# A change to a kernel

A Trainium2 kernel in raw Bass for eight cores. Each change is traced through the code before it is run; then its result is given, and at the end why.

## The inputs

From the reference program:

~~~python
kernel_name = 'mk_recurrent_d1_jaxref_r4_e6d03b'
_drawn_inputs = setup_inputs
def setup_inputs(seed: int=0):
    np.random.seed(seed)
    _w = jnp.asarray
    def _L0_attn_setup():
        import jax, jax.numpy as jnp
        import numpy as np
        B, S, D = (8, 512, 256)
        key = jax.random.key(seed)
        k1, k2, k3, k4 = jax.random.split(key, 4)
        x = jax.random.normal(k1, (B, S, D), dtype=jnp.float32)
        W0 = jax.random.normal(k2, (D, D), dtype=jnp.float32) / jnp.sqrt(jnp.float32(D))
        Wkv = jax.random.normal(k3, (2 * D, D), dtype=jnp.float32) / jnp.sqrt(jnp.float32(D))
        bkv = jax.random.normal(k4, (2 * D,), dtype=jnp.float32) * 0.01
        eta = jnp.float32(0.1)
        return {'x': x, 'W0': W0, 'Wkv': Wkv, 'bkv': bkv, 'eta': eta}
    _L0_attn_in = _L0_attn_setup()
    def _L0_ffn_setup():
        import jax, jax.numpy as jnp
        import numpy as np
        HIDDEN = 256
        NUM_EXPERTS = 16
        TOP_K = 6
        EPS = 1e-10
        key = jax.random.key(seed)
        k1, k2, k3, k4 = jax.random.split(key, 4)
        tokens = jax.random.normal(k1, (4, 512, HIDDEN), dtype=jnp.float32)
        bound = 1.0 / np.sqrt(HIDDEN)
        router_w = jax.random.uniform(k2, (NUM_EXPERTS, HIDDEN), jnp.float32, -bound, bound)
        router_b = jax.random.uniform(k3, (NUM_EXPERTS,), jnp.float32, -bound, bound)
        expert_w = jax.random.normal(k4, (NUM_EXPERTS, HIDDEN, HIDDEN), dtype=jnp.float32) / np.sqrt(HIDDEN)
        return {'tokens': tokens, 'router_w': router_w, 'router_b': router_b, 'expert_w': expert_w}
    _L0_ffn_in = _L0_ffn_setup()
    _d = {'L0_attn_x': _L0_attn_in['x'], 'L0_attn_W0': _L0_attn_in['W0'], 'L0_attn_Wkv': _L0_attn_in['Wkv'], 'L0_attn_bkv': _L0_attn_in['bkv'], 'L0_attn_eta': _L0_attn_in['eta'], 'L0_ffn_router_w': _L0_ffn_in['router_w'], 'L0_ffn_router_b': _L0_ffn_in['router_b'], 'L0_ffn_expert_w': _L0_ffn_in['expert_w']}
    _x0 = _d['L0_attn_x']
    _d['L0_attn_x'] = jax.random.normal(jax.random.fold_in(jax.random.key(seed), 1), (8, 1024, 256), dtype=_x0.dtype)
    del _x0
    return _d
def setup_inputs(seed=0):
    import zlib
    import numpy as np
    out = dict(_drawn_inputs(seed))
    spreads = {}
    factors = {'L0_attn_bkv': 200.0}
    for name, (base, spread) in spreads.items():
        noise = np.random.default_rng([zlib.crc32(name.encode()), seed]).standard_normal(out[name].shape)
        drawn = base * np.exp(spread * noise) if base else spread * noise
        out[name] = jnp.asarray(drawn.astype(out[name].dtype))
    for name, factor in factors.items():
        out[name] = (out[name] * factor).astype(out[name].dtype)
    return out
~~~

## The kernel

This version passes the check below. Parts that the changes do not touch are left out, as marked.

~~~python
import concourse.bass as bass
from concourse import mybir
from contextlib import ExitStack
FP32 = mybir.dt.float32
FP16 = mybir.dt.float16
INT32 = mybir.dt.int32
ALU = mybir.AluOpType
ACT = mybir.ActivationFunctionType
AX = mybir.AxisListType
P = 128
CORES = 8
BATCH, STEPS, D = 8, 1024, 256
COLS = D // CORES
CHUNKS = STEPS * BATCH // P
CHUNK_STEPS = P // BATCH
HALVES = D // P
EXPERTS, TOP_K = 16, 6
VR = COLS + EXPERTS
LN_EPS, EPS = 1e-5, 1e-10
X_SCALE = 256.0
W_TOP = 16384.0
EXPONENT = 0x7F800000
MAGIC = 0x5F3759DF
LOWEST = -3.4028234663852886e38
GROUP = 4
PAIRS = 48
GROUP_SPANS = [(n, n + GROUP) for n in range(0, PAIRS, GROUP)] + [(n, n + 2) for n in range(PAIRS, CHUNKS, 2)]
GROUPS = len(GROUP_SPANS)
GROUP_OF = [g for g, (a, b) in enumerate(GROUP_SPANS) for _ in range(a, b)]
GROUP_END = [b - 1 for _, b in GROUP_SPANS]
NORM_GROUPS = [(0, 2), (2, 8)] + [(n, n + 8) for n in range(8, CHUNKS, 8)]
NEWTON_STEPS = 3
EARLY_OPS = 3 * NEWTON_STEPS
EARLY_NORMS = 2
NORM_GROUP_OF = [n for n, (a, b) in enumerate(NORM_GROUPS) for _ in range(a, b)]
NORM, TURN, GRAM, SQUARE, PROD4 = 5, 4, 3, 2, 1
EXPERT_ITER = [j + (j < CHUNKS - 1) for j in range(CHUNKS)]
MARKED, CHOSEN, GATES = 1, 2, 3
GATE_ITER = [max(GROUP_END[GROUP_OF[j]] + GATES, j + (GROUP + GATES - 1 if j < PAIRS - GROUP else
                                                      GATES + 2 if j < PAIRS else GATES + 1))
             for j in range(CHUNKS)]
DIRECT = CHUNKS - 2
SUM_ITER = [GATE_ITER[j] + (j < DIRECT) for j in range(CHUNKS)]
SILU_ITER = [SUM_ITER[j] + 1 for j in GROUP_END]
BESIDE = [CHUNKS - 5, CHUNKS - 3]
LAST_ITER = CHUNKS - 1
STATS_ITER = [0 if j < 14 else 1 if j < 16 else j // GROUP * GROUP - 14 + j % GROUP // 2 for j in range(CHUNKS)]
X_RING = 8
Z_RING = 10
S_RING = 6
G_RING = 3
E_BANKS = 2
N2T = P - 16
FULL_M = 72
def program(nc, x_in, state_in, expert_in, bias_in, out):
    ctx = ExitStack()
    with ctx:
        def sb(name, shape, dt=FP32):
            return ctx.enter_context(nc.sbuf_tensor(name, shape, dt))
        def pb(name, shape):
            return ctx.enter_context(nc.psum_tensor(name, shape, FP32))
        def sem(name):
            return ctx.enter_context(nc.semaphore(name))
# ... lines 64 to 80 left out
        power = sb("power", [P, EXPERTS])
        rpower = sb("rpower", [P, EXPERTS])
        w_scale = sb("w_scale", [P, EXPERTS])
        unscale = sb("unscale", [P, EXPERTS])
# ... lines 85 to 118 left out
        rdenom = sb("rdenom", [P, G_RING, GROUP])
        total = sb("total", [P, G_RING, GROUP])
        acc = sb("acc", [P, G_RING, GROUP])
        racc = sb("racc", [P, G_RING, GROUP])
        factor = sb("factor", [P, G_RING, GROUP])
        eps_term = sb("eps_term", [P, CHUNKS])
        gate = sb("gate", [P, CHUNKS, EXPERTS])
        z_raw = sb("z_raw", [P, Z_RING, EXPERTS, COLS])
        prod = sb("prod", [P, 3, EXPERTS, COLS])
        pair = sb("pair", [P, 3, EXPERTS // 2, COLS])
        z_sum = sb("z_sum", [P, CHUNKS, COLS])
        z = sb("z", [P, G_RING, GROUP, COLS])
        y = sb("y", [P, G_RING, GROUP, COLS])
        th = sb("th", [P, G_RING, GROUP, COLS])
        silu2 = sb("silu2", [P, G_RING, GROUP, COLS])
        sg = sb("sg", [P, G_RING, GROUP, COLS])
        result = z_sum
        t_bank = pb("t_bank", [P, HALVES, D])
        gram_bank = pb("gram_bank", [P, 512])
        power_bank = pb("power_bank", [P, 512])
# ... lines 139 to 204 left out
        err_done = sem("err_done")
        err_ready = sem("err_ready")
        grad_done = sem("grad_done")
        state_ready = sem("state_ready")
        experts_done = sem("experts_done")
        experts_ready = sem("experts_ready")
        gated = sem("gated")
        gated_beside = sem("gated_beside")
        paired = sem("paired")
        summed = sem("summed")
        marked = sem("marked")
        shifted_l = sem("shifted_l")
        ex_ready = sem("ex_ready")
        replaced = sem("replaced")
        route = [sem(f"route{n}") for n in range(G_RING)]
        sel_scaled = sem("sel_scaled")
        gate_ready = sem("gate_ready")
        eps_ready = sem("eps_ready")
        z_ready = sem("z_ready")
        last_z_ready = sem("last_z_ready")
        y_ready = sem("y_ready")
        th_ready = sem("th_ready")
        silu_ready = sem("silu_ready")
        sg_ready = sem("sg_ready")
        out_ready = sem("out_ready")
        state = state_vr[:, :, 0:COLS]
        resid, value = rvl[:, :, 0:COLS], rvl[:, :, COLS:2 * COLS]
        logit, marked_logit = rvl[:, :, 2 * COLS:COLS + VR], rvl[:, :, 2 * COLS:]
        ROUTE, GUESS, NEWTON = 9, 5, 4 * NEWTON_STEPS
        def of(g):
            return slice(*GROUP_SPANS[g])
        def size(g):
            return GROUP_SPANS[g][1] - GROUP_SPANS[g][0]
        def end(g):
            return GROUP_SPANS[g][1]
        def chunk(j):
            return 0 <= j < CHUNKS
        G56, G58, G60, G62 = range(GROUPS - 4, GROUPS)
        def gated_by_vector(j):
            return j + 1 - sum(n <= j for n in BESIDE)
        def experts_at(k):
            return [j for j in range(CHUNKS) if EXPERT_ITER[j] == k]
        def group_after(k, lag):
            return [g for g in range(GROUPS) if GROUP_END[g] + lag == k]
        block = ctx.enter_context(nc.Block())
        @block.sync
        def _(sp):
            for n, (a, b) in enumerate(x_parts):
                if n == 1:
                    sp.wait_ge(small_loaded, 32)
                if n == 2:
                    sp.wait_ge(w_loaded, 16)
                sp.dma_start(x_all[:, a:b, :], x_in[:, a:b, :]).then_inc(x_loaded[n], 16)
            for g in range(GROUPS):
                sp.wait_ge(out_ready, g + 1)
                sp.dma_start(out[:, of(g), :], result[:, of(g), :]).then_inc(stored, 16)
            sp.wait_ge(stored, 16 * GROUPS)
        @block.gpsimd
        def _(pool):
            nc.gpsimd.memset(ident[:], 0.0).then_inc(pool_blank, 1)
            nc.gpsimd.memset(masks[:], 1.0).then_inc(pool_blank, 1)
            pool.wait_ge(pool_blank, 2)
            nc.gpsimd.affine_select(out=ident[:], in_=ident[:], compare_op=ALU.not_equal, fill=1.0, base=0,
                                    pattern=[[-1, P]], channel_multiplier=1).then_inc(ident_ready, 1)
# ... lines 269 to 276 left out
            for t in (m2, m4, prod8):
                nc.gpsimd.memset(t[:], 0.0).then_inc(zeros_ready, 1)
            nc.gpsimd.memset(ones[:], 1.0).then_inc(zeros_ready, 1)
            nc.gpsimd.memset(rvl[:, :, COLS + VR:], LOWEST).then_inc(zeros_ready, 1)
            def scaled_weights(h):
                pool.wait_ge(scale_step, 7)
                wide = w_scale[:].unsqueeze(2).broadcast_to([P, EXPERTS, COLS])
                nc.gpsimd.tensor_tensor(w_sq[:, h], w_raw[:, h], wide, ALU.mult).then_inc(w_scaled, 1)
            def low_weights(h):
                pool.wait_ge(w_scaled, h + 1)
                pool.wait_ge(w_high, h + 1)
                nc.gpsimd.tensor_tensor(w_lo[:, h], w_sq[:, h], w_hi[:, h], ALU.subtract).then_inc(w_low, 1)
            def newton_step(n, i):
                c, base = slice(*NORM_GROUPS[n]), NEWTON * (n - EARLY_NORMS) + 4 * i
                up = X_SCALE if i == NEWTON_STEPS - 1 else 1.0
                if i == 0:
                    pool.wait_ge(guess_step, GUESS * (n + 1))
                else:
                    pool.wait_ge(newton, base)
                nc.gpsimd.tensor_tensor(squared[:, i, c], root[i][:, c], root[i][:, c], ALU.mult).then_inc(newton, 1)
                pool.wait_ge(newton, base + 1)
                nc.gpsimd.tensor_tensor(scaled[:, i, c], squared[:, i, c], neg_half_v[:, c],
                                        ALU.mult).then_inc(newton, 1)
                pool.wait_ge(newton, base + 2)
                nc.gpsimd.tensor_scalar(correct[:, i, c], scaled[:, i, c], up, 1.5 * up, ALU.mult,
                                        ALU.add).then_inc(newton, 1)
                pool.wait_ge(newton, base + 3)
                nc.gpsimd.tensor_tensor(root[i + 1][:, c], root[i][:, c], correct[:, i, c],
                                        ALU.mult).then_inc(newton, 1)
                if i == NEWTON_STEPS - 1:
                    pool.wait_ge(newton, base + 4)
                    nc.gpsimd.tensor_tensor(shift[:, c], neg_mean[:, c], rstd[:, c], ALU.mult).then_inc(shift_ready, 1)
            def low_part(j):
                pool.wait_ge(xt_ready, 2 * (j + 1))
                r = j % X_RING
                nc.gpsimd.tensor_tensor(xt_lo[:, r].rearrange("p h t -> p (h t)"), xt[:, r].rearrange("p h t -> p (h t)"),
                                        xt_hi[:, r].rearrange("p h t -> p (h t)"), ALU.subtract).then_inc(lo_ready, 1)
            def first_factor(j):
                pool.wait_ge(m1_ready, j + 1)
                if j >= S_RING:
                    pool.wait_ge(err_done, j - S_RING + 1)
                nc.gpsimd.affine_select(out=s0[:, j % S_RING, :], in_=m1[:, j % 2, 1, :], compare_op=ALU.not_equal,
                                        fill=1.0, base=0, pattern=[[-1, P]],
                                        channel_multiplier=1).then_inc(first_ready, 1)
            def gate_beside(j):
                pool.wait_ge(experts_ready, j + 1)
                pool.wait_ge(gate_ready, GROUP_OF[j] + 1)
                pool.wait_ge(paired, j - 2)
                nc.gpsimd.tensor_tensor(prod[:, j % 3], z_raw[:, j % Z_RING],
                                        gate[:, j, :].unsqueeze(2).broadcast_to([P, EXPERTS, COLS]),
                                        ALU.mult).then_inc(gated_beside, 1)
            def pairs(j):
                if j in BESIDE:
                    pool.wait_ge(gated_beside, BESIDE.index(j) + 1)
                else:
                    pool.wait_ge(gated, gated_by_vector(j))
                if j >= 3:
                    pool.wait_ge(summed, j - 2)
                half = EXPERTS // 2
                nc.gpsimd.tensor_tensor(pair[:, j % 3].rearrange("p e c -> p (e c)"),
                                        prod[:, j % 3, 0:half].rearrange("p e c -> p (e c)"),
                                        prod[:, j % 3, half:].rearrange("p e c -> p (e c)"),
                                        ALU.add).then_inc(paired, 1)
            def shift_logits(g):
                pool.wait_ge(top_ready, end(g))
                if g >= G_RING:
                    pool.wait_ge(ex_ready, g - G_RING + 1)
                nc.gpsimd.tensor_tensor(shift_l[:, g % G_RING, 0:size(g)], logit[:, of(g), :],
                                        top[:, of(g), 0:1].broadcast_to([P, size(g), EXPERTS]),
                                        ALU.subtract).then_inc(shifted_l, 1)
            def unscaled_choice(g):
                pool.wait_ge(route[g % G_RING], ROUTE * (g // G_RING) + 1)
                if g >= G_RING:
                    pool.wait_ge(gate_ready, g - G_RING + 1)
                nc.gpsimd.tensor_tensor(sel_u[:, g % G_RING, 0:size(g)], sel[:, g % G_RING, 0:size(g)],
                                        unscale[:].unsqueeze(1).broadcast_to([P, size(g), EXPERTS]),
                                        ALU.mult).then_inc(sel_scaled, 1)
            def before_silu(g):
                pool.wait_ge(summed, end(g))
                pool.wait_ge(eps_ready, g + 1)
                if g >= G_RING:
                    pool.wait_ge(silu_ready, g - G_RING + 1)
                nc.gpsimd.tensor_tensor(z[:, g % G_RING, 0:size(g)], z_sum[:, of(g), :],
                                        eps_term[:, of(g)].unsqueeze(2).broadcast_to([P, size(g), COLS]),
                                        ALU.add).then_inc(z_ready, 1)
            def readout(g):
                pool.wait_ge(err_ready, end(g))
                if g >= G_RING:
                    pool.wait_ge(sg_ready, g - G_RING + 1)
                nc.gpsimd.tensor_tensor(y[:, g % G_RING, 0:size(g)], err[:, of(g), :], value[:, of(g), :],
                                        ALU.add).then_inc(y_ready, 1)
            def output(g):
                pool.wait_ge(sg_ready, g + 1)
                nc.gpsimd.tensor_tensor(result[:, of(g), :], sg[:, g % G_RING, 0:size(g)], x_all[:, of(g), 0:COLS],
                                        ALU.add).then_inc(out_ready, 1)
            low_part(0)
            low_part(1)
            first_factor(0)
            scaled_weights(0)
            first_factor(1)
            scaled_weights(1)
# ... lines 378 to 383 left out
            for k in range(1, LAST_ITER):
                for g in group_after(k, MARKED):
                    shift_logits(g)
                if chunk(k + SQUARE):
                    first_factor(k + SQUARE)
                for g in group_after(k, CHOSEN):
                    unscaled_choice(g)
                for j in range(DIRECT):
                    if GATE_ITER[j] == k:
                        pairs(j)
                if chunk(k + TURN):
                    low_part(k + TURN)
                for g in range(GROUPS):
                    if SILU_ITER[g] == k:
                        before_silu(g)
                        readout(g)
                for g in range(GROUPS):
                    if SILU_ITER[g] + 1 == k:
                        output(g)
                for n in range(EARLY_NORMS, len(NORM_GROUPS)):
                    for i in range(NEWTON_STEPS):
                        if STATS_ITER[NORM_GROUPS[n][1] - 1] + (i if n > EARLY_NORMS else 1) == k:
                            newton_step(n, i)
            gate_beside(CHUNKS - 5)
            unscaled_choice(G60)
            shift_logits(G62)
            pairs(CHUNKS - 5)
            before_silu(G56)
            readout(G56)
            unscaled_choice(G62)
            pairs(CHUNKS - 4)
            gate_beside(CHUNKS - 3)
            before_silu(G58)
            readout(G58)
            pairs(CHUNKS - 3)
            output(G56)
            readout(G60)
            readout(G62)
            before_silu(G60)
            output(G58)
            output(G60)
            output(G62)
        @block.scalar
        def _(act):
            act.dma_start(bias_eta[:], bias_in.broadcast_to([P, VR + 1])).then_inc(small_loaded, 16)
            act.dma_start(state_raw[:], state_in).then_inc(small_loaded, 16)
            act.dma_start(w_raw[:], expert_in).then_inc(w_loaded, 16)
            def weight_squares():
                act.wait_ge(w_loaded, 16)
                nc.scalar.activation(w_sq[:].rearrange("p h e c -> p (h e c)"),
                                     w_raw[:].rearrange("p h e c -> p (h e c)"), ACT.Square).then_inc(w_squared, 1)
            def normalize(j):
                act.wait_ge(shift_ready, NORM_GROUP_OF[j] + 1)
                if NORM_GROUP_OF[j] < EARLY_NORMS:
                    act.wait_ge(early_rstd, NORM_GROUP_OF[j] + 1)
                if j >= X_RING:
                    act.wait_ge(grad_done, j - X_RING + 1)
                nc.scalar.activation(xs[:, j % X_RING, :], x_all[:, j, :], ACT.Identity, bias=shift[:, j:j + 1],
                                     scale=rstd[:, j:j + 1]).then_inc(xn_ready, 1)
            def experts_out(j):
                act.wait_ge(experts_done, j + 1)
                if j >= Z_RING:
                    act.wait_ge(gated, j - Z_RING + 1)
                nc.scalar.activation(z_raw[:, j % Z_RING], e_bank[j % E_BANKS][:], ACT.Copy).then_inc(experts_ready, 1)
            def turned_out(j):
                act.wait_ge(turned, j + 1)
                r = j % X_RING
                if j >= X_RING:
                    act.wait_ge(experts_done, j - X_RING + 1)
                    act.wait_ge(mem_done, j - X_RING + 1)
                nc.scalar.activation(xt_hi[:, r], t_ps, ACT.Copy).then_inc(xt_ready, 1)
                nc.scalar.activation(xt[:, r], t_ps, ACT.Copy).then_inc(xt_ready, 1)
            def squares_out(j):
                act.wait_ge(sq_done, j + 1)
                if j >= 2:
                    act.wait_ge(p4_done, j - 1)
                nc.scalar.activation(m2[0:sq_w, j % 2, P:P + sq_w], n2_ps, ACT.Copy).then_inc(n2_ready, 1)
            def turned_squares_out(j):
                act.wait_ge(sq_turned, j + 1)
                nc.scalar.activation(m2[:, j % 2, 0:sq_w], m2_ps, ACT.Copy).then_inc(m2_ready, 1)
            def fourths_out(j):
                act.wait_ge(p4_done, j + 1)
                if j >= 2:
                    act.wait_ge(prod12_done, j - 1)
                nc.scalar.activation(m4[:, j % 2, 0:p4_w], p4_ps, ACT.Copy).then_inc(m4_ready, 1)
            def product4_out(j):
                act.wait_ge(prod4_done, j + 1)
                if j >= 2:
                    act.wait_ge(prod8_done, j - 1)
                nc.scalar.activation(prod4[0:96, j % 2, :], prod4_ps[0:96, 32:96], ACT.Copy).then_inc(prod4_kept, 1)
            def eighths_out(j):
                act.wait_ge(prod8_done, j + 1)
                if j >= 2:
                    act.wait_ge(prod12_done, j - 1)
                nc.scalar.activation(prod8[0:64, j % 2, :], prod8_ps[:, 32:64], ACT.Copy).then_inc(eighths_ready, 1)
            def error_out(j):
                act.wait_ge(err_done, j + 1)
                nc.scalar.activation(err[:, j, :], err_ps, ACT.Copy).then_inc(err_ready, 1)
            def exponent(g):
                act.wait_ge(shifted_l, g + 1)
                if g >= G_RING:
                    act.wait_ge(route[g % G_RING], ROUTE * (g // G_RING - 1) + 3)
                nc.scalar.activation(ex[:, g % G_RING, 0:size(g)], shift_l[:, g % G_RING, 0:size(g)], ACT.Exp).then_inc(ex_ready, 1)
            def tanh(g):
                if g < G62:
                    act.wait_ge(z_ready, g + 1)
                else:
                    act.wait_ge(last_z_ready, 1)
                if g >= G_RING:
                    act.wait_ge(silu_ready, g - G_RING + 1)
                nc.scalar.activation(th[:, g % G_RING, 0:size(g)], z[:, g % G_RING, 0:size(g)], ACT.Tanh, scale=0.5).then_inc(th_ready, 1)
            weight_squares()
            normalize(0)
            normalize(1)
            turned_out(0)
            turned_out(1)
            act.wait_ge(zeros_ready, 5)
            squares_out(0)
            turned_squares_out(0)
            fourths_out(0)
# ... lines 504 to 553 left out
        def _(dve):
            steps = [0]
            def link(ins):
                steps[0] += 1
                ins.then_inc(setup_step, 1)
                dve.wait_ge(setup_step, steps[0])
            def scaled_masks():
                dve.wait_ge(small_loaded, 32)
                link(nc.vector.tensor_scalar(neg_g[:], bias_eta[:, VR:], -2.0 / (BATCH * D * X_SCALE * X_SCALE), None,
                                             ALU.mult))
                dve.wait_ge(masks_ready, 2)
                nc.vector.tensor_scalar(masks[:], masks[:], neg_g[:], None, ALU.mult).then_inc(masks_scaled, 1)
            def first_state():
                w0, w_value = state_raw[:, :, 0:COLS], state_raw[:, :, COLS:2 * COLS]
                nc.vector.tensor_scalar(state_vr[:, :, COLS:], state_raw[:, :, COLS:], 1.0 / X_SCALE, None,
                                        ALU.mult).then_inc(vr_ready, 1)
                link(nc.vector.tensor_tensor(w0, w0, w_value, ALU.subtract))
                nc.vector.tensor_scalar(state, w0, 1.0 / X_SCALE, None, ALU.mult).then_inc(state_ready, 1)
                nc.vector.tensor_scalar(signed_bias[:, 0:COLS], bias_eta[:, 0:COLS], -1.0, None,
                                        ALU.mult).then_inc(bias_ready, 1)
                nc.vector.tensor_copy(signed_bias[:, COLS:], bias_eta[:, 0:VR]).then_inc(bias_ready, 1)
            def newton_op(n, m):
# ... lines 576 to 585 left out
                else:
                    ins = nc.vector.scalar_tensor_tensor(out=to[:, c], in0=scaled[:, i, c], scalar=1.5,
                                                         in1=root[i][:, c], op0=ALU.add, op1=ALU.mult)
                ins.then_inc(early_newton, 1)
            def scaled_deviations(n):
                c = slice(*NORM_GROUPS[n])
                dve.wait_ge(early_newton, EARLY_OPS * (n + 1))
                nc.vector.tensor_scalar(rstd[:, c], unscaled_rstd[:, c], X_SCALE, None, ALU.mult).then_inc(early_rstd, 1)
                nc.vector.scalar_tensor_tensor(out=shift[:, c], in0=neg_mean[:, c], scalar=X_SCALE,
                                               in1=unscaled_rstd[:, c], op0=ALU.mult,
                                               op1=ALU.mult).then_inc(shift_ready, 1)
            def weight_norms():
                dve.wait_ge(w_squared, 1)
                nc.vector.tensor_reduce(sq_part[:], w_sq[:].rearrange("p h e c -> p e h c"), AX.XY,
                                        ALU.add).then_inc(sq_ready, 1)
            def scale_op(m):
                if m == 0:
                    dve.wait_ge(norm_done, 1)
                else:
                    dve.wait_ge(scale_step, min(m, 5))
                if m == 0:
                    ins = nc.vector.tensor_scalar(clamped[:], norm_ps, 2.0 ** -40, None, ALU.max)
                elif m == 1:
                    ins = nc.vector.tensor_scalar(halved[:], clamped[:].bitcast(INT32), 1, None,
                                                  ALU.logical_shift_right)
                elif m == 2:
                    ins = nc.vector.tensor_scalar(shifted[:], halved[:], float(129 << 22), None, ALU.add)
                elif m == 3:
                    ins = nc.vector.tensor_scalar(power[:].bitcast(INT32), shifted[:], EXPONENT, None, ALU.bitwise_and)
                elif m == 4:
                    ins = nc.vector.reciprocal(rpower[:], power[:])
                elif m == 5:
                    ins = nc.vector.tensor_scalar(w_scale[:], rpower[:], W_TOP, None, ALU.mult)
                else:
                    ins = nc.vector.tensor_scalar(unscale[:], power[:], 1.0 / (W_TOP * X_SCALE), None, ALU.mult)
                ins.then_inc(scale_step, 1)
            def high_weights(h):
                dve.wait_ge(scale_step, 7)
                wide = w_scale[:].unsqueeze(2).broadcast_to([P, EXPERTS, COLS])
                nc.vector.tensor_tensor(w_hi[:, h], w_raw[:, h], wide, ALU.mult).then_inc(w_high, 1)
            def statistics(j):
                dve.wait_ge(x_loaded[[a <= j < b for a, b in x_parts].index(True)], 16)
                if j >= 8:
                    dve.wait_ge(mv_ready, j - 7)
                nc.vector.bn_stats(stats[:, j % 8, :], x_all[:, j, :]).then_inc(stats_ready, 1)
            def mean_and_variance(j):
                dve.wait_ge(stats_ready, j + 1)
                nc.vector.bn_aggr(mv[:, j, :], stats[:, j % 8, :]).then_inc(mv_ready, 1)
            def guesses(n):
                c, base = slice(*NORM_GROUPS[n]), GUESS * n
                dve.wait_ge(mv_ready, NORM_GROUPS[n][1])
                nc.vector.tensor_scalar(vare[:, c], mv[:, c, 1], LN_EPS, None, ALU.add).then_inc(guess_step, 1)
                nc.vector.tensor_scalar(neg_half_v[:, c], mv[:, c, 1], LN_EPS, -0.5, ALU.add,
                                        ALU.mult).then_inc(guess_step, 1)
                nc.vector.tensor_scalar(neg_mean[:, c], mv[:, c, 0], -1.0, None, ALU.mult).then_inc(guess_step, 1)
                dve.wait_ge(guess_step, base + 1)
                nc.vector.tensor_scalar(half_bits[:, c], vare[:, c].bitcast(INT32), 1, None,
                                        ALU.logical_shift_right).then_inc(guess_step, 1)
                dve.wait_ge(guess_step, base + 4)
                nc.vector.tensor_scalar(root[0][:, c].bitcast(INT32), half_bits[:, c], -1.0, float(MAGIC), ALU.mult,
                                        ALU.add).then_inc(guess_step, 1)
            def masked_gram(j):
                dve.wait_ge(gram_done, j + 1)
                if j == 0:
                    dve.wait_ge(masks_scaled, 1)
                if j >= 2:
                    dve.wait_ge(sq_done, j - 1)
                    dve.wait_ge(first_ready, j - 1)
                nc.vector.tensor_tensor(m1[:, j % 2], gram_ps.unsqueeze(1).broadcast_to([P, 2, P]), masks[:],
                                        ALU.mult).then_inc(m1_ready, 1)
            def top_logits(j):
                dve.wait_ge(resid_ready, j + 1)
                nc.vector.max(top[:, j, :], logit[:, j, :]).then_inc(top_ready, 1)
            def second_factor(j):
                dve.wait_ge(p4_done, j + 1)
                r = j % S_RING
                nc.vector.tensor_tensor(s0[0:112, r, 16:P], s0[0:112, r, 16:P], p4s_ps[0:112, :],
                                        ALU.add).then_inc(s2_ready, 1)
            def third_factor(j):
                dve.wait_ge(prod4_kept, j + 1)
                r = j % S_RING
                nc.vector.tensor_tensor(s0[0:96, r, 32:P], s0[0:96, r, 32:P], prod4_ps[0:96, :],
                                        ALU.add).then_inc(s4_ready, 1)
            def fourth_factor(j):
                dve.wait_ge(prod12_done, j + 1)
                r = j % S_RING
                nc.vector.tensor_tensor(s0[0:64, r, 64:P], s0[0:64, r, 64:P], prod8_ps,
                                        ALU.add).then_inc(s0_ready, 1)
            def residual(j):
                dve.wait_ge(mem_done, j + 1)
                if j == 0:
                    dve.wait_ge(bias_ready, 2)
                nc.vector.tensor_tensor(rvl[:, j, 0:COLS + VR], mem_ps, signed_bias[:], ALU.add).then_inc(resid_ready, 1)
            def update(j):
                dve.wait_ge(grad_done, j + 1)
                dve.wait_ge(state_ready, j + 1)
                nc.vector.scalar_tensor_tensor(out=state, in0=grad_ps.rearrange("p (h c) -> p h c", h=HALVES),
                                               scalar=neg_g[:], in1=state, op0=ALU.mult,
                                               op1=ALU.add).then_inc(state_ready, 1)
            def gate_experts(j):
                dve.wait_ge(experts_ready, j + 1)
                dve.wait_ge(gate_ready, GROUP_OF[j] + 1)
                if 3 <= j < DIRECT + 3:
                    dve.wait_ge(paired, j - 2)
                if j >= DIRECT + 3:
                    dve.wait_ge(summed, j - 2)
                nc.vector.tensor_tensor(prod[:, j % 3], z_raw[:, j % Z_RING],
                                        gate[:, j, :].unsqueeze(2).broadcast_to([P, EXPERTS, COLS]),
                                        ALU.mult).then_inc(gated, 1)
            def sum_experts(j):
                if j < DIRECT:
                    dve.wait_ge(paired, j + 1)
                    terms = pair[:, j % 3]
                else:
                    dve.wait_ge(gated, gated_by_vector(j))
                    terms = prod[:, j % 3]
                nc.vector.tensor_reduce(z_sum[:, j, :], terms.rearrange("p e c -> p c e"), AX.X,
                                        ALU.add).then_inc(summed, 1)
            def mark(g):
                dve.wait_ge(top_ready, end(g))
                nc.vector.memset(top[:, of(g), TOP_K:8], LOWEST).then_inc(marked, 1)
            def replace(j):
                g = GROUP_OF[j]
                dve.wait_ge(marked, g + 1)
                if g >= G_RING:
                    dve.wait_ge(route[g % G_RING], ROUTE * (g // G_RING - 1) + 1)
                nc.vector.match_replace(rest[:, g % G_RING, j - GROUP_SPANS[g][0], :], top[:, j, :], marked_logit[:, j, :],
                                        LOWEST).then_inc(replaced, 1)
            def choose(g):
                r, n = g % G_RING, size(g)
                dve.wait_ge(replaced, end(g))
                dve.wait_ge(ex_ready, g + 1)
                if g >= G_RING:
                    dve.wait_ge(sel_scaled, g - G_RING + 1)
                nc.vector.scalar_tensor_tensor(out=sel[:, r, 0:n], in0=rest[:, r, 0:n, 0:EXPERTS], scalar=LOWEST,
                                               in1=ex[:, r, 0:n], op0=ALU.is_equal, op1=ALU.mult).then_inc(route[g % G_RING], 1)
            def both_sums(g):
                r, n = g % G_RING, size(g)
                dve.wait_ge(route[g % G_RING], ROUTE * (g // G_RING) + 1)
                nc.vector.tensor_reduce(sel_sum[:, r, 0:n], sel[:, r, 0:n], AX.X, ALU.add).then_inc(route[g % G_RING], 1)
                nc.vector.tensor_reduce(ex_sum[:, r, 0:n], ex[:, r, 0:n], AX.X, ALU.add).then_inc(route[g % G_RING], 1)
            def denominator(g):
                r, n = g % G_RING, size(g)
                dve.wait_ge(route[g % G_RING], ROUTE * (g // G_RING) + 3)
                nc.vector.scalar_tensor_tensor(out=denom[:, r, 0:n], in0=ex_sum[:, r, 0:n], scalar=EPS,
                                               in1=sel_sum[:, r, 0:n], op0=ALU.mult, op1=ALU.add).then_inc(route[g % G_RING], 1)
            def one_over_denominator(g):
                r, n = g % G_RING, size(g)
                dve.wait_ge(route[g % G_RING], ROUTE * (g // G_RING) + 4)
                nc.vector.reciprocal(rdenom[:, r, 0:n], denom[:, r, 0:n]).then_inc(route[g % G_RING], 1)
            def weights_total(g):
                r, n = g % G_RING, size(g)
                dve.wait_ge(route[g % G_RING], ROUTE * (g // G_RING) + 5)
                nc.vector.tensor_tensor(total[:, r, 0:n], sel_sum[:, r, 0:n], rdenom[:, r, 0:n],
                                        ALU.mult).then_inc(route[g % G_RING], 1)
            def guarded_total(g):
                r, n = g % G_RING, size(g)
                dve.wait_ge(route[g % G_RING], ROUTE * (g // G_RING) + 6)
                nc.vector.tensor_scalar(acc[:, r, 0:n], total[:, r, 0:n], EPS, None, ALU.max).then_inc(route[g % G_RING], 1)
                nc.vector.tensor_scalar(eps_term[:, of(g)], total[:, r, 0:n], EPS, None,
                                        ALU.mult).then_inc(eps_ready, 1)
            def one_over_total(g):
                r, n = g % G_RING, size(g)
                dve.wait_ge(route[g % G_RING], ROUTE * (g // G_RING) + 7)
                nc.vector.reciprocal(racc[:, r, 0:n], acc[:, r, 0:n]).then_inc(route[g % G_RING], 1)
            def gate_factor(g):
                r, n = g % G_RING, size(g)
                dve.wait_ge(route[g % G_RING], ROUTE * (g // G_RING) + 8)
                nc.vector.tensor_tensor(factor[:, r, 0:n], rdenom[:, r, 0:n], racc[:, r, 0:n],
                                        ALU.mult).then_inc(route[g % G_RING], 1)
            def gates(g):
                r, n = g % G_RING, size(g)
                dve.wait_ge(route[g % G_RING], ROUTE * (g // G_RING) + 9)
                dve.wait_ge(sel_scaled, g + 1)
                nc.vector.tensor_tensor(gate[:, of(g), :], sel_u[:, r, 0:n],
                                        factor[:, r, 0:n].unsqueeze(2).broadcast_to([P, n, EXPERTS]),
                                        ALU.mult).then_inc(gate_ready, 1)
            def silu(g):
                r, n = g % G_RING, size(g)
                dve.wait_ge(th_ready, g + 1)
                if g >= G_RING:
                    dve.wait_ge(sg_ready, g - G_RING + 1)
                nc.vector.scalar_tensor_tensor(out=silu2[:, r, 0:n], in0=th[:, r, 0:n], scalar=1.0, in1=z[:, r, 0:n],
                                               op0=ALU.add, op1=ALU.mult).then_inc(silu_ready, 1)
            def sum_before_silu(g):
                dve.wait_ge(summed, end(g))
                dve.wait_ge(eps_ready, g + 1)
                dve.wait_ge(silu_ready, g - G_RING + 1)
                nc.vector.tensor_tensor(z[:, g % G_RING, 0:size(g)], z_sum[:, of(g), :],
                                        eps_term[:, of(g)].unsqueeze(2).broadcast_to([P, size(g), COLS]),
                                        ALU.add).then_inc(last_z_ready, 1)
            def product(g):
                r, n = g % G_RING, size(g)
                dve.wait_ge(silu_ready, g + 1)
                dve.wait_ge(y_ready, g + 1)
                if g >= G_RING:
                    dve.wait_ge(out_ready, g - G_RING + 1)
                nc.vector.scalar_tensor_tensor(out=sg[:, r, 0:n], in0=silu2[:, r, 0:n], scalar=0.5, in1=y[:, r, 0:n],
                                               op0=ALU.mult, op1=ALU.mult).then_inc(sg_ready, 1)
            statistics(0)
            statistics(1)
            mean_and_variance(0)
            mean_and_variance(1)
            guesses(0)
            for m in range(EARLY_OPS):
                newton_op(0, m)
            scaled_deviations(0)
            scaled_masks()
# ... lines 794 to 830 left out
            for k in range(1, LAST_ITER):
# ... lines 832 to 844 left out
                for j in range(CHUNKS):
                    if GATE_ITER[j] == k:
                        gate_experts(j)
                if chunk(k + PROD4):
                    third_factor(k + PROD4)
                for g in finished:
                    silu(g)
                for g in routed:
                    both_sums(g)
                top_logits(k)
                for g in routed:
                    denominator(g)
                for j in fresh:
                    statistics(j)
                for g in routed:
                    one_over_denominator(g)
                for g in finished:
                    product(g)
                for j in fresh:
                    mean_and_variance(j)
                for g in routed:
                    weights_total(g)
                for j in fresh:
                    if j + 1 == NORM_GROUPS[NORM_GROUP_OF[j]][1]:
                        guesses(NORM_GROUP_OF[j])
                for g in routed:
                    guarded_total(g)
# ... lines 872 to 890 left out
            fourth_factor(CHUNKS - 1)
            denominator(G60)
            residual(CHUNKS - 1)
            one_over_denominator(G60)
            weights_total(G60)
            top_logits(CHUNKS - 1)
            guarded_total(G60)
            mark(G62)
            one_over_total(G60)
            replace(CHUNKS - 2)
            replace(CHUNKS - 1)
            gate_factor(G60)
            choose(G62)
            gates(G60)
            both_sums(G62)
            gate_experts(CHUNKS - 4)
            denominator(G62)
            sum_experts(CHUNKS - 5)
            one_over_denominator(G62)
            silu(G56)
            weights_total(G62)
            product(G56)
            guarded_total(G62)
            sum_experts(CHUNKS - 4)
            one_over_total(G62)
            gate_factor(G62)
            gates(G62)
            gate_experts(CHUNKS - 2)
            silu(G58)
            gate_experts(CHUNKS - 1)
            product(G58)
            sum_experts(CHUNKS - 3)
            sum_experts(CHUNKS - 2)
            sum_experts(CHUNKS - 1)
            sum_before_silu(G62)
            silu(G60)
            product(G60)
            silu(G62)
            product(G62)
        @block.tensor
        def _(pe):
            def transposes(j):
                pe.wait_ge(xn_ready, j + 1)
                if j >= 1:
                    pe.wait_ge(xt_ready, 2 * j)
                for h in range(HALVES):
                    last = nc.tensor.transpose(t_bank[:, h, 0:P], xs[:, j % X_RING, h * P:(h + 1) * P], ident[:])
                last.then_inc(turned, 1)
            def keep_warm(n):
                for _ in range(n):
                    nc.tensor.matmul(e_bank[0][:, 0:4, :], ident[:], ident[:], start=True, stop=True)
            def norms():
                pe.wait_ge(zeros_ready, 5)
                pe.wait_ge(sq_ready, 1)
                nc.tensor.matmul(norm_ps, ones[:], sq_part[:], start=True, stop=True).then_inc(norm_done, 1)
# ... lines 946 to 957 left out
            def squares(j):
                pe.wait_ge(m1_ready, j + 1)
                if j >= 1:
                    pe.wait_ge(m4_ready, j)
                m, mt = m1[:, j % 2, 0, :], m1[:, j % 2, 1, :]
                nc.tensor.matmul(n2_ps, m[:, 0:sq_w], mt[:, 16:P], start=True, stop=True).then_inc(sq_done, 1)
            def turned_squares(j):
                pe.wait_ge(n2_ready, j + 1)
                nc.tensor.transpose(m2_ps, m2[0:sq_w, j % 2, N2T:N2T + P], ident[0:sq_w, 0:sq_w]).then_inc(sq_turned, 1)
            def fourths(j):
                pe.wait_ge(m2_ready, j + 1)
                pe.wait_ge(first_ready, j + 1)
                if j >= 1:
                    pe.wait_ge(s4_ready, j)
                sq, sqt = m2[:, j % 2, 0:P], m2[:, j % 2, N2T:N2T + P]
                nc.tensor.matmul(p4_ps, sqt, sq[:, 0:p4_w], start=True, stop=True)
                nc.tensor.matmul(p4s_ps[0:112, :], sq[:, 0:112], s0[:, j % S_RING, 16:P], start=True,
                                 stop=True).then_inc(p4_done, 1)
            def product4(j):
                pe.wait_ge(m4_ready, j + 1)
                pe.wait_ge(s2_ready, j + 1)
                nc.tensor.matmul(prod4_ps[0:96, :], m4[:, j % 2, 0:96], s0[:, j % S_RING, 32:P], start=True,
                                 stop=True).then_inc(prod4_done, 1)
            def product8(j):
                pe.wait_ge(prod4_kept, j + 1)
                if j >= 1:
                    pe.wait_ge(s0_ready, j)
                nc.tensor.matmul(eighth_ps, m4[0:96, j % 2, 0:FULL_M], prod4[0:96, j % 2, :], start=True,
                                 stop=True).then_inc(prod8_done, 1)
            def product12(j):
                pe.wait_ge(eighths_ready, j + 1)
                nc.tensor.matmul(prod12_ps, m4[0:96, j % 2, 0:FULL_M], prod8[0:96, j % 2, :], start=False, stop=True,
                                 skip_group_check=True).then_inc(prod12_done, 1)
            def memory(j):
                pe.wait_ge(state_ready, j + 1)
                if j == 0:
                    pe.wait_ge(vr_ready, 1)
                for h in range(HALVES):
                    last = nc.tensor.matmul(mem_ps, xt[:, j % X_RING, h, :], state_vr[:, h, :], start=(h == 0),
                                            stop=(h == HALVES - 1))
                last.then_inc(mem_done, 1)
            def errors(j):
                pe.wait_ge(s0_ready, j + 1)
                pe.wait_ge(resid_ready, j + 1)
                nc.tensor.matmul(err_ps, s0[:, j % S_RING, :], resid[:, j, :], start=True,
                                 stop=True).then_inc(err_done, 1)
            def gradient(j):
                pe.wait_ge(err_ready, j + 1)
                for h in range(HALVES):
                    last = nc.tensor.matmul(grad_ps[:, h * COLS:(h + 1) * COLS],
                                            xs[:, j % X_RING, h * P:(h + 1) * P], err[:, j, :], start=True, stop=True)
                last.then_inc(grad_done, 1)
            def experts(j, part):
# ... lines 1011 to 1020 left out
                if part == 5:
                    ins.then_inc(experts_done, 1)
            pe.wait_ge(ident_ready, 1)
            keep_warm(12)
# ... lines 1025 to 1089 left out
def kernel(L0_attn_x, L0_attn_W0, L0_attn_Wkv, L0_attn_bkv, L0_attn_eta, L0_ffn_router_w, L0_ffn_router_b,
# ... lines 1091 to 1094 left out
    def turned(a, core, axis):
        a = np.asarray(a)
        head, tail = np.split(a, [core * COLS], axis=axis)
        return np.concatenate([tail, head], axis=axis)
    def halves(w):
        return np.ascontiguousarray(w.reshape(HALVES, P, -1).transpose(1, 0, 2))
# ... lines 1101 to 1117 left out
    args = [nc.dram_tensor(n, a.shape, mybir.dt.from_np(a.dtype), kind="ExternalInput").ap()
            for n, a in in_maps[0].items()]
    out = nc.dram_tensor("out_rows", (P, CHUNKS, COLS), FP32, kind="ExternalOutput").ap()
# ... lines 1121 to 1125 left out
~~~

## The check

Each version is built for the chip and then run in the instruction-level simulator with its race detector on. The run must end, and the outputs must be finite and agree with the reference within bounds. A version can fail by a data race, a semaphore race, a deadlock, NaN or inf, wrong values, a read of memory that it has not written, or a refusal by the build. The simulator fills memory that was never written with NaN and refuses most reads of bytes that still belong to an earlier tile. The race detector takes semaphore waits and drains, with what follows from them, as order. Queue order serves between TensorE's matmuls and transposes, except in the row-tile case below; on another engine it does not order a compute instruction's write after an earlier compute instruction's read, whatever the distance. It also counts as data races, when nothing orders them, two engines on one PSUM bank and 32-partition quadrant, reads included; two matmuls from different row tiles of one tiling mode into one bank and quadrant; and two Pool instructions in which different Q7 cores both read or both write the same 16 partitions, the cores being counted from each operand's start partition. A wait on an engine's compute instruction covers its earlier compute instructions. Most reads of SBUF or PSUM bytes last written under another tensor's name are refused, padding included.

## Change 1, to the kernel above

~~~diff
--- before.py
+++ after.py
@@ -40,10 +40,12 @@
                                                       GATES + 2 if j < PAIRS else GATES + 1))
              for j in range(CHUNKS)]
 DIRECT = CHUNKS - 2
+QUARTERED = CHUNKS - 6
 SUM_ITER = [GATE_ITER[j] + (j < DIRECT) for j in range(CHUNKS)]
 SILU_ITER = [SUM_ITER[j] + 1 for j in GROUP_END]
 BESIDE = [CHUNKS - 5, CHUNKS - 3]
 LAST_ITER = CHUNKS - 1
+OUT_ITER = [n + 2 if n + 2 < LAST_ITER or n + 1 >= LAST_ITER else n + 1 for n in SILU_ITER]
 STATS_ITER = [0 if j < 14 else 1 if j < 16 else j // GROUP * GROUP - 14 + j % GROUP // 2 for j in range(CHUNKS)]
 X_RING = 8
 Z_RING = 10
@@ -126,6 +128,7 @@
         z_raw = sb("z_raw", [P, Z_RING, EXPERTS, COLS])
         prod = sb("prod", [P, 3, EXPERTS, COLS])
         pair = sb("pair", [P, 3, EXPERTS // 2, COLS])
+        quad = sb("quad", [P, 3, EXPERTS // 4, COLS])
         z_sum = sb("z_sum", [P, CHUNKS, COLS])
         z = sb("z", [P, G_RING, GROUP, COLS])
         y = sb("y", [P, G_RING, GROUP, COLS])
@@ -211,6 +214,7 @@
         gated = sem("gated")
         gated_beside = sem("gated_beside")
         paired = sem("paired")
+        quartered = sem("quartered")
         summed = sem("summed")
         marked = sem("marked")
         shifted_l = sem("shifted_l")
@@ -330,13 +334,24 @@
                     pool.wait_ge(gated_beside, BESIDE.index(j) + 1)
                 else:
                     pool.wait_ge(gated, gated_by_vector(j))
-                if j >= 3:
+                if 3 <= j < QUARTERED + 3:
+                    pool.wait_ge(quartered, j - 2)
+                if j >= QUARTERED + 3:
                     pool.wait_ge(summed, j - 2)
                 half = EXPERTS // 2
                 nc.gpsimd.tensor_tensor(pair[:, j % 3].rearrange("p e c -> p (e c)"),
                                         prod[:, j % 3, 0:half].rearrange("p e c -> p (e c)"),
                                         prod[:, j % 3, half:].rearrange("p e c -> p (e c)"),
                                         ALU.add).then_inc(paired, 1)
+            def quarters(j):
+                pool.wait_ge(paired, j + 1)
+                if j >= 3:
+                    pool.wait_ge(summed, j - 2)
+                fourth = EXPERTS // 4
+                nc.gpsimd.tensor_tensor(quad[:, j % 3].rearrange("p e c -> p (e c)"),
+                                        pair[:, j % 3, 0:fourth].rearrange("p e c -> p (e c)"),
+                                        pair[:, j % 3, fourth:].rearrange("p e c -> p (e c)"),
+                                        ALU.add).then_inc(quartered, 1)
             def shift_logits(g):
                 pool.wait_ge(top_ready, end(g))
                 if g >= G_RING:
@@ -365,6 +380,13 @@
                     pool.wait_ge(sg_ready, g - G_RING + 1)
                 nc.gpsimd.tensor_tensor(y[:, g % G_RING, 0:size(g)], err[:, of(g), :], value[:, of(g), :],
                                         ALU.add).then_inc(y_ready, 1)
+            def product(g):
+                r, n = g % G_RING, size(g)
+                pool.wait_ge(silu_ready, g + 1)
+                pool.wait_ge(y_ready, g + 1)
+                if g >= G_RING:
+                    pool.wait_ge(out_ready, g - G_RING + 1)
+                nc.gpsimd.tensor_tensor(sg[:, r, 0:n], silu2[:, r, 0:n], y[:, r, 0:n], ALU.mult).then_inc(sg_ready, 1)
             def output(g):
                 pool.wait_ge(sg_ready, g + 1)
                 nc.gpsimd.tensor_tensor(result[:, of(g), :], sg[:, g % G_RING, 0:size(g)], x_all[:, of(g), 0:COLS],
@@ -393,12 +415,18 @@
                         pairs(j)
                 if chunk(k + TURN):
                     low_part(k + TURN)
+                for j in range(QUARTERED):
+                    if GATE_ITER[j] == k:
+                        quarters(j)
                 for g in range(GROUPS):
                     if SILU_ITER[g] == k:
                         before_silu(g)
                         readout(g)
                 for g in range(GROUPS):
                     if SILU_ITER[g] + 1 == k:
+                        product(g)
+                for g in range(GROUPS):
+                    if OUT_ITER[g] == k:
                         output(g)
                 for n in range(EARLY_NORMS, len(NORM_GROUPS)):
                     for i in range(NEWTON_STEPS):
@@ -416,12 +444,16 @@
             before_silu(G58)
             readout(G58)
             pairs(CHUNKS - 3)
+            product(G56)
             output(G56)
             readout(G60)
             readout(G62)
             before_silu(G60)
+            product(G58)
             output(G58)
+            product(G60)
             output(G60)
+            product(G62)
             output(G62)
         @block.scalar
         def _(act):
@@ -491,7 +523,7 @@
                     act.wait_ge(last_z_ready, 1)
                 if g >= G_RING:
                     act.wait_ge(silu_ready, g - G_RING + 1)
-                nc.scalar.activation(th[:, g % G_RING, 0:size(g)], z[:, g % G_RING, 0:size(g)], ACT.Tanh, scale=0.5).then_inc(th_ready, 1)
+                nc.scalar.activation(th[:, g % G_RING, 0:size(g)], z[:, g % G_RING, 0:size(g)], ACT.Tanh).then_inc(th_ready, 1)
             weight_squares()
             normalize(0)
             normalize(1)
@@ -617,7 +649,7 @@
                 elif m == 5:
                     ins = nc.vector.tensor_scalar(w_scale[:], rpower[:], W_TOP, None, ALU.mult)
                 else:
-                    ins = nc.vector.tensor_scalar(unscale[:], power[:], 1.0 / (W_TOP * X_SCALE), None, ALU.mult)
+                    ins = nc.vector.tensor_scalar(unscale[:], power[:], 0.5 / (W_TOP * X_SCALE), None, ALU.mult)
                 ins.then_inc(scale_step, 1)
             def high_weights(h):
                 dve.wait_ge(scale_step, 7)
@@ -693,7 +725,10 @@
                                         gate[:, j, :].unsqueeze(2).broadcast_to([P, EXPERTS, COLS]),
                                         ALU.mult).then_inc(gated, 1)
             def sum_experts(j):
-                if j < DIRECT:
+                if j < QUARTERED:
+                    dve.wait_ge(quartered, j + 1)
+                    terms = quad[:, j % 3]
+                elif j < DIRECT:
                     dve.wait_ge(paired, j + 1)
                     terms = pair[:, j % 3]
                 else:
@@ -742,7 +777,7 @@
                 r, n = g % G_RING, size(g)
                 dve.wait_ge(route[g % G_RING], ROUTE * (g // G_RING) + 6)
                 nc.vector.tensor_scalar(acc[:, r, 0:n], total[:, r, 0:n], EPS, None, ALU.max).then_inc(route[g % G_RING], 1)
-                nc.vector.tensor_scalar(eps_term[:, of(g)], total[:, r, 0:n], EPS, None,
+                nc.vector.tensor_scalar(eps_term[:, of(g)], total[:, r, 0:n], 0.5 * EPS, None,
                                         ALU.mult).then_inc(eps_ready, 1)
             def one_over_total(g):
                 r, n = g % G_RING, size(g)
@@ -774,14 +809,6 @@
                 nc.vector.tensor_tensor(z[:, g % G_RING, 0:size(g)], z_sum[:, of(g), :],
                                         eps_term[:, of(g)].unsqueeze(2).broadcast_to([P, size(g), COLS]),
                                         ALU.add).then_inc(last_z_ready, 1)
-            def product(g):
-                r, n = g % G_RING, size(g)
-                dve.wait_ge(silu_ready, g + 1)
-                dve.wait_ge(y_ready, g + 1)
-                if g >= G_RING:
-                    dve.wait_ge(out_ready, g - G_RING + 1)
-                nc.vector.scalar_tensor_tensor(out=sg[:, r, 0:n], in0=silu2[:, r, 0:n], scalar=0.5, in1=y[:, r, 0:n],
-                                               op0=ALU.mult, op1=ALU.mult).then_inc(sg_ready, 1)
             statistics(0)
             statistics(1)
             mean_and_variance(0)
@@ -858,8 +885,6 @@
                     statistics(j)
                 for g in routed:
                     one_over_denominator(g)
-                for g in finished:
-                    product(g)
                 for j in fresh:
                     mean_and_variance(j)
                 for g in routed:
@@ -909,7 +934,6 @@
             one_over_denominator(G62)
             silu(G56)
             weights_total(G62)
-            product(G56)
             guarded_total(G62)
             sum_experts(CHUNKS - 4)
             one_over_total(G62)
@@ -918,15 +942,12 @@
             gate_experts(CHUNKS - 2)
             silu(G58)
             gate_experts(CHUNKS - 1)
-            product(G58)
             sum_experts(CHUNKS - 3)
             sum_experts(CHUNKS - 2)
             sum_experts(CHUNKS - 1)
             sum_before_silu(G62)
             silu(G60)
-            product(G60)
             silu(G62)
-            product(G62)
         @block.tensor
         def _(pe):
             def transposes(j):
~~~

### Trace

1. The diff, hunk by hunk.
 - Constants: CHUNKS = 1024·8/128 = 64, so QUARTERED = 58; OUT_ITER is new.
 - `quad` [P, 3, 4, 32] fp32 is 1536 bytes a partition; semaphore `quartered` is new.
 - `pairs(j)`: its ring wait becomes `quartered` for 3 ≤ j < 61, and stays `summed` for j ≥ 61.
 - `quarters(j)` is new on Pool: it reads `pair`, writes `quad`.
 - `product(g)` moves from Vector to Pool, as a plain mult of `silu2` and `y` into `sg`.
 - Pool loop: quarters at GATE_ITER, product at SILU_ITER+1, output at OUT_ITER. The tail gains four products.
 - Tanh loses `scale=0.5`; `unscale` and `eps_term` gain a factor 0.5.
 - `sum_experts` reads `quad` for j < 58. Vector's product and its calls go.

2. Schedule by hand. There are 12 groups of four and 8 pairs, so GROUPS = 20 and G56..G62 are 16..19. GATE_ITER is j+6 for j ≤ 43; j = 44..47 give 50, 50, 51, 52; from 48 on it is j+4 (48 gives 52, 57 gives 61, 58 gives 62). The loop runs k = 1..62, so quarters(0..57) all run and pairs(58) is the last looped pairs. sum_experts for j < 58 asks `quartered` ≥ j+1, at most 58, which Pool reaches.

3. Can pairs(j) wait on a quarters(j−3) issued later on Pool? At one k, all pairs come before all quarters, so four chunks in one iteration would lock.
 - At most two share one: 44 and 45 at k=50, 47 and 48 at k=52.
 - pairs(3) at k=9 asks `quartered` ≥ 1, from quarters(0) at k=6.
 - pairs(45) asks 43, from quarters(42) at k=48. pairs(48) asks 46, from quarters(45) at k=50.
 - pairs(60) asks 58, quarters(57) at k=61.
 - pairs(61) asks `summed` ≥ 59, meaning sum_experts(58), the actual reader of slot 58%3 = 1.
 Each increment precedes its wait.

4. The `quad` ring. quarters(j) asks `summed` ≥ j−2, so sum_experts(j−3) has read that slot. Its SUM_ITER is GATE_ITER+1: quarters(48) at k=52 asks sum_experts(45), of iteration 51; quarters(47) asks sum_experts(44), also 51. The read after write is closed by `dve.wait_ge(quartered, j + 1)`.
 Both operands flatten to 4·32 = 128 elements, `pair` experts 0:4 and 4:8, and the result adds all 16 experts. The write of `pair` reaches quarters through `pool.wait_ge(paired, j + 1)`, needed since the Trainium skill's GPSIMD page says consecutive Pool instructions are no barrier between Q7 cores. All these operands start at partition 0.

5. Quarters now stand behind low_part(k+4), so a sum at Vector's next iteration depends on that low_part. Does a loop close? low_part waits for `xt_ready`; turned_out asks `experts_done` and `mem_done` eight chunks back. Vector's masked_gram(k+2+2) concerns the same chunk, k+4, two iterations later. The gram and most loop lines of Scalar and Tensor are left out, so this is only shown to look back on printed lines; none needs the later sum.

6. Does `prod` lose a protection? gate_experts still waits `paired` ≥ j−2, and gate_beside does too. sum_experts dropped its `paired` wait, but reads `quad` only, and quarters itself waited for pairs.

7. Product on Pool: the ring waits. SILU_ITER is GATE_ITER[end]+2: group 10 gives 51, 11 gives 54, 12 gives 55, 13 gives 57, 14 gives 59, 15 gives 61, G56 gives 63.
 - OUT_ITER is +2, except group 15: 63 < 63 is false and 62 ≥ 63 is false, so 62, where product(15) precedes output(15). G56 gets 65, outside the loop, and the tail serves it.
 - product(14) at 60 asks output(11) at 56; product(15) at 62 asks output(12) at 57. product(13) at 58 asks output(10) at 53.
 - readout(14) at 59 asks `sg_ready` from product(11) at 55; readout(15) at 61 asks product(12) at 56.
 Outputs keep group order, so `out_ready` still counts groups for the stores.

8. Waits removed with Vector's product: `silu_ready`, `y_ready`, `out_ready`. Does a later Vector write lean on the last two? silu keeps `sg_ready` ≥ g−2, now meaning Pool's product has read `silu2`. Vector writes `z_sum`, `gate`, `eps_term` per chunk without reuse; `sel` has `sel_scaled`, `m1` has `first_ready`. `sg` and `y` are wholly Pool's now, with waits on their own completions. Nothing printed is left uncovered.

9. The tail. Pool runs product(G56) after pairs(61). Vector's silu(G56) follows gate_experts(60) and sum_experts(59), and needs before_silu(G56), earlier on Pool. pairs(61) needs gate_beside(61), which needs gates(G60), earlier on Vector than silu(G56). readout(G62) asks `sg_ready` ≥ 17, product(G56), just ahead of it. before_silu(G60) then frees silu(G60); product(G58) asks silu(G58), which needs before_silu(G58), earlier on Pool. silu(G62) asks 17 too. sum_before_silu(G62) asks `silu_ready` ≥ 17, silu(G56). product(G62) asks `out_ready` ≥ 17, output(G56). No circle.

10. Pool in iteration k waits at product(g) for Vector's silu(g). The removed version waited at that place through output(g) for a Vector instruction behind silu, so the new wait is shorter. `finished` is set in unseen lines.

11. Values. `unscale` halves `gate`, so `z_sum` halves; `eps_term` halves; z holds half the true sum, on G62's path also. tanh(z) equals the old tanh(0.5·z). (th+1)·z is the full SiLU, so dropping the 0.5 in product is right. `acc` uses unhalved `total`, so the normaliser stands. Powers of two cost no accuracy.

12. Legality: Pool operands are all SBUF fp32, plain tensor_tensor, no PSUM. The 1536 bytes are small; the total cannot be formed. One semaphore more among the 256 on the core, of which some are reserved.

13. Weighing: the riskiest new access is pairs(j) overwriting `pair` while quarters still reads it, closed by `pool.wait_ge(quartered, j - 2)`; the sharpest order question is the tail's product(G56) before readout(G62), which holds. What remains is unseen loop order around low_part. The forecast is that it passes.

Verdict before the run: it passes the check (chance of passing: 90 in 100).

### Result

The version passed the check. It also gave the right result on a Trainium2 chip.

## Why change 1 passed

A near version deadlocked:

~~~text
DeadlockException: Deadlock detected!
simulate(): machine quiescent with 5 timeline(s) still parked — deadlock:
  Core 0: SP is stuck at I-102 (DMACopy, kernel.py:263): out_ready (Sem185) is 19 and must be >= 20. Everything found on this core that adds to it has run; PL I-1473 (TensorTensor, kernel.py:391) is the last in program order.
  Core 0: ACT is stuck at I-8982 (EventSemaphore, just after kernel.py:524): barrier_Pool_Activation_PE_DVE_SP_release (Sem97) is 0 and must be >= 1. PL I-8991 (EventSemaphore) would add 4, but comes 1 instruction after I-8990, where PL is stuck.
[cut]
~~~

From that version to this one:

~~~diff
--- before.py
+++ after.py
@@ -46,4 +46,5 @@
 BESIDE = [CHUNKS - 5, CHUNKS - 3]
 LAST_ITER = CHUNKS - 1
+OUT_ITER = [n + 2 if n + 2 < LAST_ITER or n + 1 >= LAST_ITER else n + 1 for n in SILU_ITER]
 STATS_ITER = [0 if j < 14 else 1 if j < 16 else j // GROUP * GROUP - 14 + j % GROUP // 2 for j in range(CHUNKS)]
 X_RING = 8
@@ -425,5 +426,6 @@
                     if SILU_ITER[g] + 1 == k:
                         product(g)
-                    if SILU_ITER[g] + 2 == k:
+                for g in range(GROUPS):
+                    if OUT_ITER[g] == k:
                         output(g)
                 for n in range(EARLY_NORMS, len(NORM_GROUPS)):
~~~

The easiest place to lose an instruction is the hand-over from Pool's loop, `for k in range(1, LAST_ITER)` (k = 1 to 62), to its tail, which calls output only for G56 to G62.

Group 15 covers chunks 54 and 55. GATE_ITER[55] = 59, SUM_ITER is 60 and SILU_ITER is 61. The near version issued output at `SILU_ITER[g] + 2 == k`, which for group 15 is 63. No iteration has that number, and the tail does not name the group, so its output is never issued. G56 has SILU_ITER 63 and belongs to the tail.

The message agrees: `out_ready (Sem185) is 19 and must be >= 20`, with every increment found already run. SP's last wait on `out_ready`, `sp.wait_ge(out_ready, g + 1)` at g = 19, asks for 20 and only 19 outputs exist. The near version's tail products do not stop on this: product(G62) asks for 17, which 15 looped outputs plus those of G56 and G58 supply. ACT stands at a closing barrier, likely as a consequence.

OUT_ITER sends group 15 to `n + 1`, 62, where the product loop stands before the output loop in the same iteration. Groups up to 14 keep +2 (group 14 at 61), and G56 gets 65, outside the loop. Twenty outputs are issued, in group order. The rule comes from the code and the message: each counted increment must be issued.

The trace in hindsight. The forecast was right. Step 7 decided it: it worked out that group 15 would miss iteration 63, gets 62, and follows product(15) there. Its iterations and counts recount correctly, as do those of steps 2, 3, 4 and 9.

Step 6 is false as written: `sum_experts` "dropped its `paired` wait, but reads `quad` only". That holds for j < 58; for 58 to 61 it keeps `dve.wait_ge(paired, j + 1)` and reads `pair`, and for 62 and 63 it reads `prod`.

Step 4 gives a loose ground for `pool.wait_ge(paired, j + 1)`. The rule on Q7 cores concerns a core that reads partitions another core wrote, and here every operand starts at partition 0, so each core reads back its own. The wait is needed because the race detector takes waits and drains, not Pool's queue order, as order.

Steps 5 and 10 rested on left-out loop lines. The pass settles, for the simulator, the doubt about quarters behind low_part; the chip run gave the right result separately.

To carry over. When a change delays a step of a software pipeline by an iteration, recompute the last groups' iterations against the loop's end and the hand-written tail, and check that the issued increments equal the consumer's final wait.
